# A change to a kernel

A Trainium2 kernel in raw Bass. Each change is traced through the code before it is run; then its result is given, and at the end why.

## The inputs

From the reference program:

~~~python
kernel_name = 'mk_hybrid_d1_jaxref_r8_d1c295'
~~~

The reference program's inputs, by name, type and shape:

~~~text
L0_attn_a_x: float32 [16, 256, 128]
L0_attn_a_Wq: float32 [128, 128]
L0_attn_a_Wk: float32 [128, 128]
L0_attn_a_Wv: float32 [128, 128]
L0_attn_a_Wff: float32 [128, 128]
L0_attn_a_bff: float32 [128]
L0_attn_b_Wq: float32 [128, 128]
L0_attn_b_bq: float32 [128]
L0_attn_b_Wk: float32 [128, 128]
L0_attn_b_bk: float32 [128]
L0_attn_b_Wv: float32 [128, 128]
L0_attn_b_bv: float32 [128]
L0_attn_b_Wo: float32 [128, 128]
L0_attn_b_bo: float32 [128]
L0_attn_b_scale: float32 [1]
L0_ffn_wg: float32 [8, 128]
L0_ffn_bg: float32 [8]
L0_ffn_Wgate: float32 [8, 512, 128]
L0_ffn_Wup: float32 [8, 512, 128]
L0_ffn_Wdown: float32 [8, 128, 512]
~~~

## The kernel

This version passes the check below. Parts that the changes do not touch are left out, as marked.

~~~python
from contextlib import ExitStack
import numpy as np
import concourse.bass as bass
from concourse import mybir
F32 = mybir.dt.float32
F32R = mybir.dt.float32r
BF16 = mybir.dt.bfloat16
I32 = mybir.dt.int32
ACT = mybir.ActivationFunctionType
ALU = mybir.AluOpType
AX = mybir.AxisListType
B, S, D = 16, 256, 128
HEADS = 16
DH = D // HEADS
TOKENS = B * S
P = 128
TILES = TOKENS // P
QUAD = 4
GROUPS = HEADS // QUAD
HALVES = 2
H_TOKENS = TOKENS // HALVES
H_TILES = TILES // HALVES
STEPS = B * GROUPS // HALVES
ROUNDS = H_TILES // QUAD
ROW = 32
SHIFT_ROW = 3 * DH
EXPERTS = 8
HIDDEN = 512
CHUNKS = HIDDEN // P
SLOT_TILES = 2 * H_TILES + EXPERTS
EPS = 1e-5
AHEAD = 2
MASKED = -100000.0
THETA = 10000.0
Q_SCALE_A = float(1.0 / np.sqrt(np.float32(D)))
BIG = 3.0e38
C_IDENT = 0
C_TRI = C_IDENT + P
C_COS = C_TRI + P
C_SIN = C_COS + S
C_KBIAS = C_SIN + S
C_RANK = C_KBIAS + 1
C_START = C_RANK + EXPERTS
C_QMASK = C_START + SLOT_TILES
C_KEEP = C_QMASK + 2 * P
C_KMASK = 0
C_PERM = 2 * P
N_PERM = 4 * GROUPS * P
C_STAGED = C_PERM + N_PERM
def at_least(engine, semaphore, value):
    if not (isinstance(value, int) and value <= 0):
        engine.wait_ge(semaphore, value)
def pipelined(engine, body, first, n, steps, unroll):
    assert first % unroll == 0 and (n - first) % unroll == 0
    for t in range(first):
        body(t, t % unroll)
    with engine.Fori(0, (n - first) // unroll) as turn:
        for u in range(unroll):
            body(turn * unroll + (first + u), u)
    for t in range(n, steps):
        body(t, t % unroll)
class Hybrid:
    def __init__(self, nc, ctx, dram):
# ... lines 64 to 80 left out
        self.eps4 = sb("eps4", [P, 1])
        self.stack = [sb(f"stack{i}", [P, 2 * S], F32R) for i in range(GROUPS)]
        self.q_shifted = [sb(f"q_shifted{i}", [P, S], F32R) for i in range(2)]
        self.row_max = [sb(f"row_max{i}", [P, 2, QUAD, ROW]) for i in range(2)]
        self.v_ones = [sb(f"v_ones{g}", [P, 2, QUAD, ROW]) for g in range(GROUPS)]
        self.out_t = [sb(f"out_t{i}", [P, S]) for i in range(2)]
        self.junk = self.sb("junk", [P, QUAD, P + S], BF16)
# ... lines 88 to 106 left out
        self.PS = ctx.enter_context(nc.psum_tensor("PS", [P, 8, 512], F32))
        self.x_slots, self.y_slots = (
            [nc.dram_tensor(f"{n}_slots{h}", (SLOT_TILES * P, D), F32, kind="Internal").ap()
# ... lines 110 to 113 left out
    def sb(self, name, shape, dt=F32):
        return self.ctx.enter_context(self.nc.sbuf_tensor(name, shape, dt))
    def sem(self, name):
        self.used.append(self.nc.alloc_semaphore(name))
        return self.used[-1]
    def fresh_semaphores(self):
        self.nc.clear_and_free_semaphores(self.used)
        self.nc.all_engine_barrier()
        self.used = []
    def setup(self):
# ... lines 124 to 128 left out
        W = EXPERTS * HIDDEN
# ... lines 130 to 138 left out
        with nc.Block() as block:
            @block.sync
            def _(sp):
                for i in range(3):
                    sp.dma_start(pieces[i][0], d[pieces[i][2]][:, pieces[i][3]]).then_inc(raw[i], 16)
                sp.dma_start(table, d["staged"]).then_inc(staged, 16)
                sp.dma_start(self.consts[:, :], d["consts"]).then_inc(loaded, 16)
                sp.dma_start(self.X[:, 0:H_TILES, :], x[:, 0:H_TILES, :]).then_inc(loaded, 16)
                for n, w in self.w_att.items():
                    sp.dma_start(w[:, :], d[f"w_{n}"]).then_inc(loaded, 16)
                sp.dma_start(self.w_route[:, :], d["w_route"]).then_inc(loaded, 16)
                sp.dma_start(self.w_down[:, :], d["w_down"]).then_inc(loaded, 16)
                sp.wait_ge(lo_ready, 1)
                sp.dma_start(pieces[3][0], d[pieces[3][2]][:, pieces[3][3]]).then_inc(raw[3], 16)
                sp.wait_ge(cleared, 1)
                blank = self.row_max[0][:, :, :, :].rearrange("p q j r -> p (q j r)")
                for h in range(HALVES):
                    rows = self.x_slots[h].rearrange("(p c r) d -> p c (r d)", p=P, r=2)
                    sp.dma_start(rows, blank.unsqueeze(1).to_broadcast((P, SLOT_TILES // 2, 2 * D)))\
                      .then_inc(zeroed, 16)
                sp.wait_ge(lo_ready, 3)
                sp.dma_start(self.X[:, H_TILES:, :], x[:, H_TILES:, :]).then_inc(loaded, 16)
                sp.wait_ge(loaded, 16 * (n_loads + 1))
                sp.wait_ge(zeroed, 16 * HALVES)
            @block.scalar
            def _(act):
                n = 0
                for name, b in self.bias.items():
                    src = d[f"bias_{name}"]
                    if name == "scale":
                        src = src.rearrange("(o n) -> o n", o=1).to_broadcast((P, 1))
                    else:
                        src = src.rearrange("(p o) -> p o", o=1)
                    act.dma_start(b[:, :], src).then_inc(small, 16)
                    n += 16
                for name, r in self.rows.items():
                    act.dma_start(r[:, :], d[f"rows_{name}"].rearrange("(o n) -> o n", o=1)
                                  .to_broadcast((P, D))).then_inc(small, 16)
                    n += 16
                act.dma_start(self.b_route[:, :], d["b_route"].rearrange("(o n) -> o n", o=1)
                              .to_broadcast((P, EXPERTS))).then_inc(small, 16)
                for i, (at, parts, _, cols) in enumerate(pieces):
                    act.wait_ge(raw[i], 16)
                    act.activation(parts[0][:, cols], at, ACT.Copy).then_inc(hi_ready, 1)
                act.wait_ge(small, n + 16)
            @block.gpsimd
            def _(pool):
                for i in range(2):
                    pool.memset(self.row_max[i][:, :, :, :], 0.0).then_inc(cleared, 1)
                for g in range(GROUPS):
                    pool.memset(self.v_ones[g][:, :, :, :], 0.0).then_inc(ones_set, 1)
                    pool.wait_ge(ones_set, g + 1)
                    pool.memset(self.v_ones[g][:, :, :, DH:DH + 1], 1.0)
                pool.memset(self.ones[:, :], 1.0)
                pool.memset(self.eps4[:, :], EPS / 4)
                for cols in self.tile_cols:
                    pool.memset(cols[:, :], 0)
            @block.vector
            def _(dve):
                for i, (at, parts, _, cols) in enumerate(pieces):
                    dve.wait_ge(hi_ready, i + 1)
                    dve.tensor_tensor(parts[1][:, cols], at, parts[0][:, cols].bitcast(F32), ALU.subtract)\
                       .then_inc(lo_ready, 1)
                dve.wait_ge(staged, 16)
                dve.tensor_copy(self.perm[:, :], table[:, C_PERM:C_PERM + N_PERM])
                dve.tensor_copy(self.key_mask[:, :], table[:, C_KMASK:C_KMASK + 2 * P])
                dve.wait_ge(loaded, 16 * n_loads)
                dve.tensor_copy(self.ident_b[:, :], self.ident)
    def norm_sems(self, tag):
        return {n: self.sem(f"{tag}_{n}") for n in
                ("stats_done", "var_done", "root_done", "newton_done", "xn_done")}
    def carry_wait(self, dve, j=0):
        dve.memset(self.carrier[:, j:j + 1], 0.0)
# ... lines 212 to 219 left out
    def norm_root(self, act, i, u, s):
        act.wait_ge(s["var_done"], QUAD * i + QUAD)
        act.activation(self.root[u][:, :], self.mean_var[u][:, :, 1], ACT.Sqrt,
                       bias=self.eps4[:, :], scale=0.25).then_inc(s["root_done"], 1)
    def norm_rows(self, dve, i, u, s, xn, base):
# ... lines 225 to 236 left out
        for j in range(QUAD):
            dve.tensor_scalar(xn[:, j, :], self.X[:, base + QUAD * i + j, :], self.mean_var[u][:, j, 0:1],
                              self.rstd[u][:, j:j + 1], ALU.subtract, ALU.mult).then_inc(s["xn_done"], 1)
    def ring(self, at, n, *dims):
        out = []
        for i in range(2):
            v = self.scratch[:, at + i * n:at + (i + 1) * n]
            if dims:
                v = v.rearrange("p (t d) -> p t d", t=dims[0])
            out.append(v)
        return out
    def project(self, tag, half, rotary, pool_job=None):
        nc, PS = self.nc, self.PS
        base = half * H_TILES
        s = self.norm_sems(tag)
        xT_done, xT_ready, proj_done, v_done, hi_ready, rot_done, qk_used, v_used = (
            self.sem(f"{tag}_{n}") for n in ("xT_done", "xT_ready", "proj_done", "v_done", "hi_ready",
                                             "rot_done", "qk_used", "v_used"))
        xn = self.ring(0, 512, QUAD)
        xT = self.ring(1024, 512)
        turned = [self.scratch[:, 2048 + 512 * i:2560 + 512 * i] for i in range(2)]
        part = [self.scratch[:, 3072 + 512 * i:3584 + 512 * i] for i in range(2)]
        kinds = ("q", "k", "qs", "ks") if rotary else ("q", "k")
        L = "b" if rotary else "a"
        T_BANK, V_BANK = 0, 7
        bank = {"q": 1, "k": 2, "qs": 3, "ks": 4}
        hi = {"q": self.q_hi, "k": self.k_hi}
        lo = {"q": self.q_lo, "k": self.k_lo}
        cols = lambda i: bass.ds(i * 512, 512)
        with nc.Block() as block:
            if pool_job is not None:
                block.gpsimd(pool_job)
            @block.vector
            def _(dve):
                def rotate(i):
                    for n, kind in enumerate(("q", "k")):
                        at_least(dve, rot_done, 6 * i + 3 * n)
                        for m, (src, trig) in enumerate(((kind, C_COS), (kind + "s", C_SIN))):
                            dve.wait_ge(proj_done, len(kinds) * i + kinds.index(src) + 1)
                            dve.scalar_tensor_tensor(
                                out=part[m].rearrange("p (b s) -> p b s", b=2),
                                in0=PS[:, bank[src], :].rearrange("p (b s) -> p b s", b=2),
                                scalar=self.bias[src][:, 0:1],
                                in1=self.consts[:, trig:trig + S].unsqueeze(1).to_broadcast((P, 2, S)),
                                op0=ALU.add, op1=ALU.mult).then_inc(rot_done, 1)
                        dve.wait_ge(rot_done, 6 * i + 3 * n + 2)
                        at_least(dve, qk_used, 2 * i + n - 1)
                        dve.tensor_tensor(turned[n], part[0], part[1], ALU.add)\
                           .then_inc(rot_done, 1)
                def low_parts(i):
                    for n, kind in enumerate(("q", "k")):
                        dve.wait_ge(hi_ready, 2 * i + n + 1)
                        value = turned[n] if rotary else PS[:, bank[kind], :]
                        scale = (self.bias["scale"][:, 0:1] if rotary else Q_SCALE_A) if kind == "q" else 1.0
                        dve.scalar_tensor_tensor(out=lo[kind][:, cols(i)], in0=value, scalar=scale,
                                                 in1=hi[kind][:, cols(i)].bitcast(F32), op0=ALU.mult,
                                                 op1=ALU.subtract).then_inc(qk_used, 1)
                def body(t, u):
                    if not (isinstance(t, int) and t >= ROUNDS):
                        self.norm_stats(dve, t, u, s, base)
                    if not (isinstance(t, int) and t < 1):
                        i = t - 1
                        if rotary:
                            rotate(i)
                        low_parts(i)
                        if rotary:
                            dve.wait_ge(v_done, i + 1)
                            dve.tensor_tensor(self.work[:, bass.ds(QUAD * i + base, QUAD), :],
                                              PS[:, V_BANK, :].rearrange("p (t d) -> p t d", t=QUAD),
                                              self.rows["b_v"][:, :].unsqueeze(1).to_broadcast((P, QUAD, D)),
                                              ALU.add).then_inc(v_used, 1)
                    if not (isinstance(t, int) and t >= ROUNDS):
                        self.norm_rows(dve, t, u, s, xn[u], base)
                pipelined(dve, body, 2, ROUNDS, ROUNDS + 1, 2)
            @block.tensor
            def _(pe):
                def body(i, u):
                    pe.wait_ge(s["xn_done"], QUAD * i + QUAD)
                    at_least(pe, xT_ready, i)
                    for j in range(QUAD):
                        mm = pe.transpose(PS[:, T_BANK, j * P:(j + 1) * P], xn[u][:, j, :], self.ident)
                    mm.then_inc(xT_done, 1)
                    pe.wait_ge(xT_ready, i + 1)
                    at_least(pe, qk_used, 2 * i)
                    for kind in kinds:
                        pe.matmul(PS[:, bank[kind], :], self.w_att[f"{L}_{kind}"][:, :], xT[u],
                                  start=True, stop=True).then_inc(proj_done, 1)
                    at_least(pe, v_used, i)
                    for j in range(QUAD):
                        mm = pe.matmul(PS[:, V_BANK, j * D:(j + 1) * D], xT[u][:, j * P:(j + 1) * P],
                                       self.w_att[f"{L}_v"][:, :], start=True, stop=True)
                    mm.then_inc(v_done, 1)
                pipelined(pe, body, 2, ROUNDS, ROUNDS, 2)
            @block.scalar
            def _(act):
                def body(t, u):
                    if not (isinstance(t, int) and t >= ROUNDS):
                        self.norm_root(act, t, u, s)
                    if not (isinstance(t, int) and t < 1):
                        i = t - 1
                        for n, kind in enumerate(("q", "k")):
                            if rotary:
                                act.wait_ge(rot_done, 6 * i + 3 * n + 3)
                            else:
                                act.wait_ge(proj_done, 2 * i + n + 1)
                            value = turned[n] if rotary else PS[:, bank[kind], :]
                            scale = (self.bias["scale"][:, 0:1] if rotary else Q_SCALE_A) if kind == "q" else 1.0
                            act.activation(hi[kind][:, cols(i)], value, ACT.Copy, scale=scale)\
                               .then_inc(hi_ready, 1)
                        if not rotary:
                            act.wait_ge(v_done, i + 1)
                            act.activation(self.work[:, bass.ds(QUAD * i + base, QUAD), :],
                                           PS[:, V_BANK, :].rearrange("p (t d) -> p t d", t=QUAD),
                                           ACT.Copy).then_inc(v_used, 1)
                    if not (isinstance(t, int) and t >= ROUNDS):
                        act.wait_ge(xT_done, t + 1)
                        act.activation(xT[u], PS[:, T_BANK, :], ACT.Copy).then_inc(xT_ready, 1)
                pipelined(act, body, 2, ROUNDS, ROUNDS + 1, 2)
    def attend(self, tag, half, causal):
        nc, PS = self.nc, self.PS
        base = half * H_TILES
        (stack_done, stack_ready, score_done, max_ready, shift_done, q_ready, scoreT_done, probs_ready,
         pv_done, outT_ready, out_done, rec_ready, out_used, v_ready) = (
            self.sem(f"{tag}_{n}") for n in
            ("stack_done", "stack_ready", "score_done", "max_ready", "shift_done", "q_ready",
             "scoreT_done", "probs_ready", "pv_done", "outT_ready", "out_done", "rec_ready",
             "out_used", "v_ready"))
        probs = [self.scratch[:, 2048 * i:2048 * (i + 1)].rearrange("p (j n) -> p j n", j=QUAD)
                 for i in range(2)]
        KEYS_BANK, SCORE_BANK, PV_BANK, STACK_BANK = 0, 4, 6, 7
        per_head = 2 if causal else 1
        left = P if causal else 0
        def exists(t, late):
            return not isinstance(t, int) or 0 <= t - late < STEPS
        with nc.Block() as block:
            @block.tensor
            def _(pe):
                def stack_parts(t, g):
                    at_least(pe, stack_ready, 2 * t)
                    at_least(pe, q_ready, t - 1)
                    tokens = bass.ds((t - g) * (S // GROUPS), S)
                    for n, parts in enumerate(((self.q_hi, self.q_lo), (self.k_hi, self.k_lo))):
                        for m, part in enumerate(parts):
                            c = ((2 * n + m) * GROUPS + g) * P
                            mm = pe.matmul(PS[:, STACK_BANK, n * S:(n + 1) * S], self.perm[:, c:c + P],
                                           part[:, tokens], start=(m == 0), stop=(m == 1))
                    mm.then_inc(stack_done, 1)
                def scores(s, g, j):
                    at_least(pe, max_ready, per_head * (QUAD * s + j - 1))
                    out = PS[:, SCORE_BANK + j % 2, :]
                    r = slice(ROW * j, ROW * j + ROW)
                    for q in range(2):
                        mm = pe.matmul(out[:, q * S:(q + 1) * S], self.stack[g][r, q * P:(q + 1) * P],
                                       self.stack[g][r, S:2 * S], start=True, stop=True,
                                       skip_group_check=True)
                    mm.then_inc(score_done, 1)
                def shifts(s, g):
                    pe.wait_ge(max_ready, per_head * QUAD * (s + 1))
                    for q in range(2):
                        mm = pe.transpose(PS[:, STACK_BANK, q * P:(q + 1) * P],
                                          self.row_max[g % 2][:, q, :, :].rearrange("p j r -> p (j r)"),
                                          self.ident)
                    mm.then_inc(shift_done, 1)
                def scores_t(s, g, part):
                    at_least(pe, probs_ready, 2 * s + part - 1)
                    for j in (2 * part, 2 * part + 1):
                        out = PS[:, KEYS_BANK + j, :]
                        r = slice(ROW * j, ROW * j + ROW)
                        for k in range(2):
                            at = (1 - k) * S
                            mm = pe.matmul(out[:, at:at + S], self.stack[g][r, S + k * P:S + (k + 1) * P],
                                           self.q_shifted[g % 2][r, :], start=(k == 0),
                                           stop=(k == 1 and not causal), skip_group_check=True)
                        if causal:
                            mm = pe.matmul(out[:, P:3 * P], self.ident_b[:, :], self.key_mask[:, :],
                                           start=False, stop=True, skip_group_check=True)
                    mm.then_inc(scoreT_done, 1)
                def products(s, g, k):
                    skip = left if k == 1 else 0
                    at = (1 - k) * S + skip
                    for j in range(QUAD):
                        mm = pe.matmul(PS[ROW * j:ROW * j + ROW, PV_BANK, skip:S],
                                       self.v_ones[g][:, k, j, :], probs[g % 2][:, j, at:at + S - skip],
                                       start=(k == 0), stop=(k == 1), skip_group_check=True)
                    if k == 1:
                        mm.then_inc(pv_done, 1)
                def body(t, g):
                    g1, g2, g3 = ((g - late) % GROUPS for late in (1, 2, 3))
                    if exists(t, 1):
                        pe.wait_ge(stack_ready, 2 * t)
                        scores(t - 1, g1, 0)
                    if exists(t, 3):
                        pe.wait_ge(q_ready, t - 2)
                        scores_t(t - 3, g3, 0)
                    if exists(t, 5):
                        pe.wait_ge(outT_ready, t - 4)
                        for q in range(2):
                            mm = pe.transpose(PS[:, PV_BANK, S + q * P:S + (q + 1) * P],
                                              self.out_t[g1 % 2][:, q * P:(q + 1) * P], self.ident)
                        mm.then_inc(out_done, 1)
                    if exists(t, 2):
                        shifts(t - 2, g2)
                    if exists(t, 1):
                        scores(t - 1, g1, 1)
                    if exists(t, 3):
                        scores_t(t - 3, g3, 1)
                    if exists(t, 1):
                        scores(t - 1, g1, 2)
                    if exists(t, 0):
                        stack_parts(t, g)
                    if exists(t, 4):
                        pe.wait_ge(probs_ready, 2 * (t - 3))
                        pe.wait_ge(v_ready, t - 3)
                        at_least(pe, out_used, t - 4)
                        products(t - 4, g, 0)
                    if exists(t, 1):
                        scores(t - 1, g1, 3)
                    if exists(t, 4):
                        products(t - 4, g, 1)
                pipelined(pe, body, 8, STEPS, STEPS + 5, 4)
            @block.scalar
            def _(act):
                def body(t, g):
                    if exists(t, 5):
                        act.wait_ge(pv_done, t - 4)
                        at_least(act, out_done, t - 6)
                        act.activation(self.out_t[(g - 1) % 2][:, :], PS[:, PV_BANK, 0:S], ACT.Copy)\
                           .then_inc(outT_ready, 1)
                    if exists(t, 3):
                        s = t - 3
                        for part in range(2):
                            act.wait_ge(scoreT_done, 2 * s + part + 1)
                            at_least(act, pv_done, s - 1)
                            act.activation(probs[(g - 3) % 2][:, 2 * part:2 * part + 2, left:2 * S],
                                           PS[:, KEYS_BANK + 2 * part:KEYS_BANK + 2 * part + 2, left:2 * S],
                                           ACT.Exp).then_inc(probs_ready, 1)
                    if exists(t, 0):
                        act.wait_ge(stack_done, t + 1)
                        at_least(act, scoreT_done, 2 * (t - 3))
                        act.activation(self.stack[g][:, 0:S], PS[:, STACK_BANK, 0:S], ACT.Copy)\
                           .then_inc(stack_ready, 1)
                        act.activation(self.stack[g][:, S:2 * S], PS[:, STACK_BANK, S:2 * S], ACT.Identity,
                                       bias=self.consts[:, C_KBIAS:C_KBIAS + 1]).then_inc(stack_ready, 1)
                pipelined(act, body, 8, STEPS, STEPS + 5, 4)
            @block.vector
            def _(dve):
                def maxima(s, g, j):
                    dve.wait_ge(score_done, QUAD * s + j + 1)
                    out = PS[:, SCORE_BANK + j % 2, :]
                    to = self.row_max[g % 2]
                    if not causal:
                        dve.tensor_reduce(to[:, :, j, SHIFT_ROW:SHIFT_ROW + 1],
                                          out.rearrange("p (q k) -> p q k", q=2),
                                          AX.X, ALU.max).then_inc(max_ready, 1)
                        return
                    self.carry_wait(dve, j)
                    junk = self.junk[:, j, :]
                    dve.tensor_tensor_reduce(junk[:, 0:P], out[:, 0:P], self.q_mask[:, P:2 * P], 1.0, -BIG,
                                             ALU.add, ALU.max, to[:, 0, j, SHIFT_ROW:SHIFT_ROW + 1])\
                       .then_inc(max_ready, 1)
                    dve.tensor_tensor_reduce(junk[:, P:P + S], out[:, S:2 * S], self.q_mask, 1.0, -BIG, ALU.add,
                                             ALU.max, to[:, 1, j, SHIFT_ROW:SHIFT_ROW + 1])\
                       .then_inc(max_ready, 1)
                def body(t, g):
                    g1, g2 = ((g - late) % GROUPS for late in (1, 2))
                    if exists(t, 1):
                        maxima(t - 1, g1, 0)
                    if exists(t, 5):
                        s = t - 5
                        dve.wait_ge(out_done, s + 1)
                        rows = PS[:, PV_BANK, S:2 * S].rearrange("p (q j r) -> p q j r", q=2, j=QUAD)
                        dve.reciprocal(self.rec_den[:, :, :], rows[:, :, :, DH]).then_inc(rec_ready, 1)
                        dve.wait_ge(rec_ready, s + 1)
                        batch2 = (s - g1) // 2 if isinstance(s, int) else (t - (g1 + 5)) // 2
                        out = self.work[:, bass.ds(batch2 + base, 2), ROW * g1:ROW * g1 + ROW]\
                            .rearrange("p q (j d) -> p q j d", j=QUAD)
                        dve.tensor_tensor(out, rows[:, :, :, 0:DH],
                                          self.rec_den[:, :, :].unsqueeze(3).to_broadcast((P, 2, QUAD, DH)),
                                          ALU.mult).then_inc(out_used, 1)
                    if exists(t, 2):
                        dve.wait_ge(shift_done, t - 1)
                        dve.tensor_tensor(self.q_shifted[g % 2][:, :], self.stack[g2][:, 0:S].bitcast(F32),
                                          PS[:, STACK_BANK, 0:S], ALU.subtract).then_inc(q_ready, 1)
                    if exists(t, 1):
                        maxima(t - 1, g1, 1)
                    if exists(t, 1):
                        maxima(t - 1, g1, 2)
                        maxima(t - 1, g1, 3)
                pipelined(dve, body, 8, STEPS, STEPS + 5, 4)
            @block.gpsimd
            def _(pool):
                def body(s, g):
                    at_least(pool, pv_done, s - 3)
                    tiles = bass.ds((s - g) // 2 + base, 2)
                    pool.tensor_copy(self.v_ones[g][:, :, :, 0:DH],
                                     self.work[:, tiles, ROW * g:ROW * g + ROW]
                                     .rearrange("p q (j d) -> p q j d", j=QUAD)).then_inc(v_ready, 1)
                pipelined(pool, body, 4, STEPS, STEPS, 4)
    def finish(self, tag, half):
        nc, PS = self.nc, self.PS
        L = tag[0]
        base = half * H_TILES
        s = self.norm_sems(tag + "_f")
        (att_copied, aT_done, aT_ready, o_done, o_used, x_ready, xT_done, xT_ready, lg_done, lg_used,
         kept0, kept1) = (
            self.sem(f"{tag}_f_{n}") for n in
            ("att_copied", "aT_done", "aT_ready", "o_done", "o_used", "x_ready", "xT_done", "xT_ready",
             "lg_done", "lg_used", "kept0", "kept1"))
        kept = [kept0, kept1]
        att = self.ring(0, 512, QUAD)
        aT = self.ring(1024, 512)
        xn = self.ring(2048, 512, QUAD)
        xT = self.ring(3072, 512)
        AT_BANK, O_BANK, XT_BANK, LG_BANK = 0, 1, 3, 4
        def stages(t):
            if isinstance(t, int):
                return t < ROUNDS, t >= 1
            return True, True
        with nc.Block() as block:
            @block.gpsimd
            def _(pool):
                def body(i, u):
                    at_least(pool, aT_done, i - 1)
                    pool.tensor_copy(att[u], self.work[:, bass.ds(QUAD * i + base, QUAD), :])\
                        .then_inc(att_copied, 1)
                pipelined(pool, body, 2, ROUNDS, ROUNDS, 2)
            @block.tensor
            def _(pe):
                def body(t, u):
                    one, two = stages(t)
                    if one:
                        pe.wait_ge(att_copied, t + 1)
                        at_least(pe, aT_ready, t)
                        for j in range(QUAD):
                            mm = pe.transpose(PS[:, AT_BANK, j * P:(j + 1) * P], att[u][:, j, :], self.ident)
                        mm.then_inc(aT_done, 1)
                        pe.wait_ge(aT_ready, t + 1)
                        at_least(pe, o_used, t - 1)
                        for j in range(QUAD):
                            mm = pe.matmul(PS[:, O_BANK + u, j * D:(j + 1) * D], aT[u][:, j * P:(j + 1) * P],
                                           self.w_att[f"{L}_o"][:, :], start=True, stop=True)
                        mm.then_inc(o_done, 1)
                    if two:
                        i = t - 1
                        pe.wait_ge(s["xn_done"], QUAD * i + QUAD)
                        at_least(pe, xT_ready, i)
                        for j in range(QUAD):
                            mm = pe.transpose(PS[:, XT_BANK, j * P:(j + 1) * P], xn[1 - u][:, j, :], self.ident)
                        mm.then_inc(xT_done, 1)
                        pe.wait_ge(xT_ready, i + 1)
                        at_least(pe, lg_used, i)
                        for j in range(QUAD):
                            mm = pe.matmul(PS[:, LG_BANK, j * EXPERTS:(j + 1) * EXPERTS],
                                           xT[1 - u][:, j * P:(j + 1) * P], self.w_route[:, :],
                                           start=True, stop=True)
                        mm.then_inc(lg_done, 1)
                pipelined(pe, body, 2, ROUNDS, ROUNDS + 1, 2)
            @block.scalar
            def _(act):
                def body(t, u):
                    one, two = stages(t)
                    if one:
                        act.wait_ge(aT_done, t + 1)
                        act.activation(aT[u], PS[:, AT_BANK, :], ACT.Copy).then_inc(aT_ready, 1)
                    if two:
                        i = t - 1
                        act.wait_ge(xT_done, i + 1)
                        act.activation(xT[1 - u], PS[:, XT_BANK, :], ACT.Copy).then_inc(xT_ready, 1)
                    if one:
                        self.norm_root(act, t, u, s)
                pipelined(act, body, 2, ROUNDS, ROUNDS + 1, 2)
            @block.vector
            def _(dve):
                def body(t, u):
                    one, two = stages(t)
                    if one:
                        X4 = self.X[:, bass.ds(QUAD * t + base, QUAD), :]
                        dve.wait_ge(o_done, t + 1)
                        dve.tensor_tensor(X4, PS[:, O_BANK + u, :].rearrange("p (t d) -> p t d", t=QUAD),
                                          X4, ALU.add).then_inc(o_used, 1)
                        dve.wait_ge(o_used, t + 1)
                        dve.tensor_tensor(X4, X4, self.rows[f"{L}_o"][:, :].unsqueeze(1)
                                          .to_broadcast((P, QUAD, D)), ALU.add).then_inc(x_ready, 1)
                        dve.wait_ge(x_ready, t + 1)
                        self.norm_stats(dve, t, u, s, base)
                    if two:
                        i = t - 1
                        dve.wait_ge(lg_done, i + 1)
                        dve.tensor_tensor(self.logits[:, bass.ds(QUAD * i + base, QUAD), :],
                                          PS[:, LG_BANK, 0:QUAD * EXPERTS].rearrange("p (t e) -> p t e", t=QUAD),
                                          self.b_route[:, :].unsqueeze(1).to_broadcast((P, QUAD, EXPERTS)),
                                          ALU.add).then_inc(lg_used, 1)
                    if one:
                        at_least(dve, kept[u], 8 * (t - u) if not isinstance(t, int) else 16 * (t // 2))
                        self.norm_rows(dve, t, u, s, xn[u], base)
                pipelined(dve, body, 2, ROUNDS, ROUNDS + 1, 2)
            @block.sync
            def _(sp):
                def body(i, u):
                    sp.wait_ge(s["xn_done"], QUAD * i + QUAD)
                    sp.dma_start(self.work[:, bass.ds(QUAD * i + base, QUAD), :], xn[u]).then_inc(kept[u], 16)
                pipelined(sp, body, 2, ROUNDS, ROUNDS, 2)
                for k in kept:
                    sp.wait_ge(k, 16 * (ROUNDS // 2))
    def route(self, tag, half):
        nc, PS = self.nc, self.PS
        done, counted, exp_in, exp_out = (
            self.sem(f"{tag}_r_{n}") for n in ("done", "counted", "exp_in", "exp_out"))
        N = H_TILES * EXPERTS
        big = [self.scratch[:, N * i:N * (i + 1)].rearrange("p (t e) -> p t e", e=EXPERTS)
               for i in range(10)]
        mask1, mask2, picked, tmp, tmp2, total, run0, run1, place, _unused = big
        at = 10 * N
        vec = [self.scratch[:, at + H_TILES * i:at + H_TILES * (i + 1)] for i in range(8)]
        m1, m2, mx, diff, ratio, one_plus, pos, _v = vec
        at += 8 * H_TILES
        eight = [self.scratch[:, at + EXPERTS * i:at + EXPERTS * (i + 1)] for i in range(8)]
        e_cnt, e_a, e_b, e_c, e_base, e_end, e_x, e_y = eight
        at += 8 * EXPERTS
        cmp = self.scratch[:, at:at + SLOT_TILES * EXPERTS].rearrange("p (i e) -> p i e", e=EXPERTS)
        at += SLOT_TILES * EXPERTS
        cnt = self.scratch[:, at:at + SLOT_TILES]
        ints, cols_of = (self.tile_cols[half][:, AHEAD:AHEAD + n] for n in (EXPERTS, SLOT_TILES))
        mine = slice(half * H_TILES, (half + 1) * H_TILES)
        wide = lambda v: v.unsqueeze(2).to_broadcast((P, H_TILES, EXPERTS))
        per_tile = lambda v: v.unsqueeze(1).to_broadcast((P, H_TILES, EXPERTS))
        rank = self.consts[:, C_RANK:C_RANK + EXPERTS]
        starts = self.consts[:, C_START:C_START + SLOT_TILES]
        with nc.Block() as block:
            @block.vector
            def _(dve):
                count = [0]
                def then(ins):
                    count[0] += 1
                    ins.then_inc(done, 1)
                    dve.wait_ge(done, count[0])
                def best(values, best_value, mask):
                    then(dve.tensor_reduce(best_value, values, AX.X, ALU.max))
                    then(dve.tensor_tensor(tmp, values, wide(best_value), ALU.is_equal))
                    then(dve.tensor_tensor(tmp2, tmp, per_tile(rank), ALU.mult))
                    then(dve.tensor_reduce(mx, tmp2, AX.X, ALU.max))
                    then(dve.tensor_tensor(mask, tmp2, wide(mx), ALU.is_equal))
                best(self.logits[:, mine, :], m1, mask1)
                then(dve.scalar_tensor_tensor(out=place, in0=mask1, scalar=-BIG, in1=self.logits[:, mine, :],
                                              op0=ALU.mult, op1=ALU.add))
                best(place, m2, mask2)
                then(dve.tensor_tensor(picked, mask1, mask2, ALU.add))
                dve.tensor_tensor(diff, m2, m1, ALU.subtract).then_inc(exp_in, 1)
                dve.wait_ge(counted, 2)
                then(dve.tensor_copy(total, PS[:, 1, 0:N].rearrange("p (t e) -> p t e", e=EXPERTS)))
                src, dst = total, run0
                k = 1
                while k < H_TILES:
                    then(dve.tensor_copy(dst[:, 0:k, :], src[:, 0:k, :]))
                    then(dve.tensor_tensor(dst[:, k:H_TILES, :], src[:, k:H_TILES, :], src[:, 0:H_TILES - k, :],
                                           ALU.add))
                    src, dst = dst, (run1 if dst is run0 else run0)
                    k *= 2
                then(dve.tensor_scalar(e_cnt, src[:, H_TILES - 1, :], float(P - 1), None, ALU.add))
                then(dve.tensor_copy(ints, e_cnt))
                shift = P.bit_length() - 1
                then(dve.tensor_scalar(ints, ints, shift, shift, ALU.arith_shift_right,
                                       ALU.logical_shift_left))
                then(dve.tensor_copy(e_a, ints))
                cur, nxt, k = e_a, e_b, 1
                while k < EXPERTS:
                    then(dve.tensor_copy(nxt[:, 0:k], cur[:, 0:k]))
                    then(dve.tensor_tensor(nxt[:, k:EXPERTS], cur[:, k:EXPERTS], cur[:, 0:EXPERTS - k],
                                           ALU.add))
                    cur, nxt = nxt, (e_c if nxt is e_b else e_b)
                    k *= 2
                then(dve.tensor_tensor(e_base, cur, e_a, ALU.subtract))
                then(dve.tensor_tensor(place, src, total, ALU.subtract))
                then(dve.tensor_tensor(place, place, per_tile(e_base), ALU.add))
                then(dve.tensor_tensor(place, place, PS[:, 0, 0:N].rearrange("p (t e) -> p t e", e=EXPERTS),
                                       ALU.add))
                for mask, slot in ((mask1, self.slot[0]), (mask2, self.slot[1])):
                    then(dve.tensor_tensor(tmp, place, mask, ALU.mult))
                    then(dve.tensor_reduce(pos, tmp, AX.X, ALU.add))
                    then(dve.tensor_copy(slot[:, mine], pos))
                then(dve.tensor_tensor(cmp, cur.unsqueeze(1).to_broadcast((P, SLOT_TILES, EXPERTS)),
                                       starts.unsqueeze(2).to_broadcast((P, SLOT_TILES, EXPERTS)),
                                       ALU.is_le))
                then(dve.tensor_reduce(cnt, cmp, AX.X, ALU.add))
                then(dve.tensor_scalar(cnt, cnt, float(EXPERTS - 1), float(HIDDEN), ALU.min, ALU.mult))
                then(dve.tensor_copy(cols_of, cnt))
                dve.wait_ge(exp_out, 1)
                then(dve.tensor_scalar(one_plus, ratio, 1.0, None, ALU.add))
                then(dve.reciprocal(self.gate[0][:, mine], one_plus))
                then(dve.tensor_tensor(self.gate[1][:, mine], self.gate[0][:, mine], ratio, ALU.mult))
            @block.tensor
            def _(pe):
                flat = picked.rearrange("p t e -> p (t e)")
                pe.wait_ge(done, 12)
                pe.matmul(PS[:, 0, 0:N], self.tri, flat, start=True, stop=True).then_inc(counted, 1)
                pe.matmul(PS[:, 1, 0:N], self.ones[:, :], flat, start=True, stop=True).then_inc(counted, 1)
            @block.scalar
            def _(act):
                act.wait_ge(exp_in, 1)
                act.activation(ratio, diff, ACT.Exp).then_inc(exp_out, 1)
# ... lines 737 to 746 left out
    def gather(self, tag, half, rows):
        DEEP = 4
# ... lines 749 to 776 left out
    def experts(self, tag, half, pool_job):
        nc, PS = self.nc, self.PS
# ... lines 779 to 783 left out
        LOADS = 4
        loaded, stored = [self.sem(f"{tag}_e_loaded{i}") for i in range(LOADS)], [stored0, stored1]
        xs = [self.scratch[:, P * i:P * (i + 1)] for i in range(LOADS)]
        xT = [[self.stack[2 * i + k][:, 0:P] for k in range(2)] for i in range(2)]
        w_gate, w_up = self.w_gate, self.w_up
        sg = self.ring(512, 512)
# ... lines 790 to 792 left out
        XT_BANK, GATE_BANK, UP_BANK, HT_BANK, Y_BANK = 0, 1, 3, 5, 7
        N = SLOT_TILES
        LATE = 4
        slot_rows = lambda t: bass.ds(t * P, P)
        x_slots, y_slots = self.x_slots[half], self.y_slots[half]
        def stages(t):
            if isinstance(t, int):
                return t < N, 1 <= t <= N, t >= 2
            return True, True, True
        with nc.Block() as block:
            @block.sync
            def _(sp):
                def body(t, v):
                    if not (isinstance(t, int) and t >= N):
                        at_least(sp, xT_done, t - LOADS + 1)
                        sp.dma_start(xs[v], x_slots[slot_rows(t), :]).then_inc(loaded[v], 16)
                    if not (isinstance(t, int) and t < LATE):
                        i = t - LATE
                        k = (v - LATE) % 2
                        sp.wait_ge(y_ready, i + 1)
                        sp.dma_start(y_slots[slot_rows(i), :], ys[k]).then_inc(stored[k], 16)
                pipelined(sp, body, LATE, N, N + LATE, LOADS)
                for st in stored:
                    sp.wait_ge(st, 16 * (N // 2))
# ... lines 817 to 819 left out
            def _(pe):
                cols = [None]
                def body(t, v):
                    one, two, three = stages(t)
                    u = v % 2
                    if v == 0:
                        _, cols[0] = nc.values_load_multi_w_load_instructions(
                            self.tile_cols[half][0:1, bass.ds(t, 5)], engines=[nc.tensor.engine],
                            min_val=0, max_val=(EXPERTS - 1) * HIDDEN,
                            skip_runtime_bounds_check_because="route() clamps them")
                    e_new, e_old = cols[0][v + 1], cols[0][v]
                    if one:
                        pe.wait_ge(loaded[v], 4 * (t - v) + 16)
                        at_least(pe, xT_ready, 2 * t)
                        pe.transpose(PS[:, XT_BANK, 0:P], xs[v], self.ident).then_inc(xT_done, 1)
                    if three:
                        i = t - 2
                        pe.wait_ge(h_ready, i + 1)
                        at_least(pe, hT_ready, i - 1)
                        for c in range(CHUNKS):
                            mm = pe.transpose(PS[:, HT_BANK + u, c * P:(c + 1) * P],
                                              hid[u][:, c * P:(c + 1) * P], self.ident)
                        mm.then_inc(hT_done, 1)
                    if two:
                        i = t - 1
                        pe.wait_ge(xT_ready, 2 * i + 2)
                        for w, bank, free, done in ((w_gate, GATE_BANK, silu_ready, gate_done),
                                                    (w_up, UP_BANK, h_ready, up_done)):
                            at_least(pe, free, i - 1)
                            for n, (a, b) in enumerate(((1, 0), (0, 1), (0, 0))):
                                mm = pe.matmul(PS[:, bank + 1 - u, :], xT[1 - u][a],
                                               w[b][:, bass.ds(e_new, HIDDEN)],
                                               start=(n == 0), stop=(n == 2))
                            mm.then_inc(done, 1)
                    if three:
                        pe.wait_ge(hT_ready, t - 1)
                        at_least(pe, y_ready, t - 2)
                        for c in range(CHUNKS):
                            mm = pe.matmul(PS[:, Y_BANK, 0:D], hT[u][:, c * P:(c + 1) * P],
                                           self.w_down[:, bass.ds(e_old + c * D, D)],
                                           start=(c == 0), stop=(c == CHUNKS - 1))
                        mm.then_inc(y_done, 1)
                pipelined(pe, body, 4, N, N + 2, 4)
            @block.scalar
            def _(act):
                def body(t, u):
                    one, two, three = stages(t)
                    if three:
                        i = t - 2
                        act.wait_ge(hT_done, i + 1)
                        act.activation(hT[u], PS[:, HT_BANK + u, :], ACT.Copy).then_inc(hT_ready, 1)
                    if two:
                        i = t - 1
                        act.wait_ge(gate_done, i + 1)
                        act.activation(sg[1 - u], PS[:, GATE_BANK + 1 - u, :], ACT.Silu)\
                           .then_inc(silu_ready, 1)
                pipelined(act, body, 4, N, N + 2, 2)
            @block.vector
            def _(dve):
                def body(t, u):
                    one, two, three = stages(t)
                    if one:
                        dve.wait_ge(xT_done, t + 1)
                        dve.tensor_copy(xT[u][0], PS[:, XT_BANK, 0:P]).then_inc(xT_ready, 1)
                        dve.wait_ge(xT_ready, 2 * t + 1)
                        dve.tensor_tensor(xT[u][1], PS[:, XT_BANK, 0:P], xT[u][0].bitcast(F32),
                                          ALU.subtract).then_inc(xT_ready, 1)
                    if two:
                        i = t - 1
                        dve.wait_ge(silu_ready, i + 1)
                        dve.wait_ge(up_done, i + 1)
                        dve.tensor_tensor(hid[1 - u], PS[:, UP_BANK + 1 - u, :], sg[1 - u], ALU.mult)\
                           .then_inc(h_ready, 1)
                    if three:
                        i = t - 2
                        at_least(dve, stored[u], 8 * (t - u) - 16 if not isinstance(t, int) else 16 * (i // 2))
                        dve.wait_ge(y_done, i + 1)
                        dve.tensor_copy(ys[u], PS[:, Y_BANK, 0:D]).then_inc(y_ready, 1)
                pipelined(dve, body, 4, N, N + 2, 2)
    def combine(self, tag, half):
        nc = self.nc
        DEEP = 8
# ... lines 902 to 907 left out
            def _(pool):
                for n in range(H_TILES):
                    t = first + n
                    at_least(pool, x_done, n - DEEP + 1)
                    for k in range(2):
                        pool.indirect_dma_start(
                            y[n % DEEP][k], None, self.y_slots[half],
                            bass.IndirectOffsetOnAxis(ap=self.slot[k][:, t:t + 1], axis=0))\
                            .then_inc(gathered[n % DEEP], 16)
            @block.vector
            def _(dve):
                for n in range(H_TILES):
                    t = first + n
                    dve.wait_ge(gathered[n % DEEP], 32 * (n // DEEP + 1))
                    for k, step in enumerate((half_done, x_done)):
                        dve.scalar_tensor_tensor(out=self.X[:, t, :], in0=y[n % DEEP][k],
                                                 scalar=self.gate[k][:, t:t + 1], in1=self.X[:, t, :],
                                                 op0=ALU.mult, op1=ALU.add).then_inc(step, 1)
                        if k == 0:
                            dve.wait_ge(half_done, n + 1)
            @block.sync
            def _(sp):
                out = self.dram["out"].rearrange("(t p) d -> p t d", p=P)
                sp.dma_start(out[:, 0:first, :], self.X[:, 0:first, :]).then_inc(out_done, 16)
                for i in range(ROUNDS):
                    sp.wait_ge(x_done, QUAD * (i + 1))
                    t = slice(first + QUAD * i, first + QUAD * (i + 1))
                    sp.dma_start(out[:, t, :], self.X[:, t, :]).then_inc(out_done, 16)
                sp.wait_ge(out_done, 16 * (ROUNDS + 1))
def build(nc, dram):
    with ExitStack() as ctx:
        k = Hybrid(nc, ctx, dram)
        k.setup()
        for layer, causal in (("a", False), ("b", True)):
            for half in range(HALVES):
                tag = f"{layer}{half}"
                job = k.scatter(f"{layer}0", 0) if half == 1 else \
                    (k.gather("a1", 1, k.y_rows) if layer == "b" else None)
                k.project(tag, half, rotary=causal, pool_job=job)
                k.attend(tag + "_s", half, causal)
# ... lines 948 to 954 left out
def constants():
# ... lines 956 to 962 left out
    keep[:, C_SIN:C_SIN + S] = np.sin(angle) * np.where(p % 2 == 0, -1, 1)[:, None]
    keep[:, C_KBIAS] = p % ROW == SHIFT_ROW
    keep[:, C_RANK:C_RANK + EXPERTS] = EXPERTS - np.arange(EXPERTS)
    keep[:, C_START:C_START + SLOT_TILES] = np.arange(SLOT_TILES) * P
# ... lines 967 to 970 left out
    for n, blocks in enumerate(((0, 1), (2,), (0, 2), (1,))):
        for g in range(GROUPS):
            for j in range(QUAD):
                for b in blocks:
                    for d in range(DH):
                        staged[DH * (QUAD * g + j) + d,
                               C_PERM + (n * GROUPS + g) * P + ROW * j + DH * b + d] = 1
    return keep, staged
def kernel(**inputs):
# ... lines 980 to 1004 left out
    dram = {n: nc.dram_tensor(f"in_{n}", v.shape, _mybir.dt.from_np(v.dtype), kind="ExternalInput").ap()
            for n, v in arrays.items()}
    dram["out"] = nc.dram_tensor("out", (TOKENS, D), F32, kind="ExternalOutput").ap()
# ... lines 1008 to 1011 left out
~~~

## The check

Each version is built for the chip and then run in the instruction-level simulator with its race detector on. The run must end, and the outputs must be finite and agree with the reference within bounds. A version can fail by a data race, a semaphore race, a deadlock, NaN or inf, wrong values, a read of memory that it has not written, or a refusal by the build. The simulator fills memory that was never written with NaN and refuses most reads of bytes that still belong to an earlier tile.

## Change 1, to the kernel above

~~~diff
--- before.py
+++ after.py
@@ -411,48 +411,46 @@
                             mm = pe.matmul(out[:, P:3 * P], self.ident_b[:, :], self.key_mask[:, :],
                                            start=False, stop=True, skip_group_check=True)
                     mm.then_inc(scoreT_done, 1)
-                def products(s, g, k):
-                    skip = left if k == 1 else 0
-                    at = (1 - k) * S + skip
-                    for j in range(QUAD):
-                        mm = pe.matmul(PS[ROW * j:ROW * j + ROW, PV_BANK, skip:S],
-                                       self.v_ones[g][:, k, j, :], probs[g % 2][:, j, at:at + S - skip],
-                                       start=(k == 0), stop=(k == 1), skip_group_check=True)
-                    if k == 1:
-                        mm.then_inc(pv_done, 1)
+                def products(s, g):
+                    for k in range(2):
+                        skip = left if k == 1 else 0
+                        at = (1 - k) * S + skip
+                        for j in range(QUAD):
+                            mm = pe.matmul(PS[ROW * j:ROW * j + ROW, PV_BANK, skip:S],
+                                           self.v_ones[g][:, k, j, :], probs[g % 2][:, j, at:at + S - skip],
+                                           start=(k == 0), stop=(k == 1), skip_group_check=True)
+                    mm.then_inc(pv_done, 1)
                 def body(t, g):
                     g1, g2, g3 = ((g - late) % GROUPS for late in (1, 2, 3))
+                    if exists(t, 2):
+                        shifts(t - 2, g2)
                     if exists(t, 1):
                         pe.wait_ge(stack_ready, 2 * t)
                         scores(t - 1, g1, 0)
                     if exists(t, 3):
                         pe.wait_ge(q_ready, t - 2)
                         scores_t(t - 3, g3, 0)
+                    if exists(t, 1):
+                        scores(t - 1, g1, 1)
                     if exists(t, 5):
                         pe.wait_ge(outT_ready, t - 4)
                         for q in range(2):
                             mm = pe.transpose(PS[:, PV_BANK, S + q * P:S + (q + 1) * P],
                                               self.out_t[g1 % 2][:, q * P:(q + 1) * P], self.ident)
                         mm.then_inc(out_done, 1)
-                    if exists(t, 2):
-                        shifts(t - 2, g2)
                     if exists(t, 1):
-                        scores(t - 1, g1, 1)
+                        scores(t - 1, g1, 2)
                     if exists(t, 3):
                         scores_t(t - 3, g3, 1)
-                    if exists(t, 1):
-                        scores(t - 1, g1, 2)
                     if exists(t, 0):
                         stack_parts(t, g)
+                    if exists(t, 1):
+                        scores(t - 1, g1, 3)
                     if exists(t, 4):
                         pe.wait_ge(probs_ready, 2 * (t - 3))
                         pe.wait_ge(v_ready, t - 3)
                         at_least(pe, out_used, t - 4)
-                        products(t - 4, g, 0)
-                    if exists(t, 1):
-                        scores(t - 1, g1, 3)
-                    if exists(t, 4):
-                        products(t - 4, g, 1)
+                        products(t - 4, g)
                 pipelined(pe, body, 8, STEPS, STEPS + 5, 4)
             @block.scalar
             def _(act):
@@ -499,8 +497,13 @@
                        .then_inc(max_ready, 1)
                 def body(t, g):
                     g1, g2 = ((g - late) % GROUPS for late in (1, 2))
+                    if exists(t, 2):
+                        dve.wait_ge(shift_done, t - 1)
+                        dve.tensor_tensor(self.q_shifted[g % 2][:, :], self.stack[g2][:, 0:S].bitcast(F32),
+                                          PS[:, STACK_BANK, 0:S], ALU.subtract).then_inc(q_ready, 1)
                     if exists(t, 1):
                         maxima(t - 1, g1, 0)
+                        maxima(t - 1, g1, 1)
                     if exists(t, 5):
                         s = t - 5
                         dve.wait_ge(out_done, s + 1)
@@ -513,12 +516,6 @@
                         dve.tensor_tensor(out, rows[:, :, :, 0:DH],
                                           self.rec_den[:, :, :].unsqueeze(3).to_broadcast((P, 2, QUAD, DH)),
                                           ALU.mult).then_inc(out_used, 1)
-                    if exists(t, 2):
-                        dve.wait_ge(shift_done, t - 1)
-                        dve.tensor_tensor(self.q_shifted[g % 2][:, :], self.stack[g2][:, 0:S].bitcast(F32),
-                                          PS[:, STACK_BANK, 0:S], ALU.subtract).then_inc(q_ready, 1)
-                    if exists(t, 1):
-                        maxima(t - 1, g1, 1)
                     if exists(t, 1):
                         maxima(t - 1, g1, 2)
                         maxima(t - 1, g1, 3)
~~~

### Trace

**Step 1. The hunks, in order.**
- `products(s, g, k)` becomes `products(s, g)` with an inner loop over k. It touches PV_BANK (6), `v_ones[g]`, `probs[g % 2]` and `pv_done`.
- PE `body`: `shifts(t - 2, g2)` moves to the top of the trip, ahead of `pe.wait_ge(stack_ready, 2 * t)`. It touches STACK_BANK (7) columns 0:256, `row_max`, `max_ready` and `shift_done`.
- PE `body`: `scores(…, 1)` moves before the `out_t` transposes, `scores(…, 2)` moves before `scores_t(…, 1)`, and `scores(…, 3)` comes before both halves of `products`. Banks 4, 5, 0 to 3, and 6.
- DVE `body`: the `q_shifted` subtract moves to the top, and `maxima(…, 1)` moves before the `out_done` block. It touches `shift_done`, `q_ready`, bank 7, bank 6, `rec_den` and `work`.

**Step 2. `products`.** The eight matmuls keep their order: k=0 with start for the four j, then k=1 with stop. `mm.then_inc(pv_done, 1)` sits after the k loop, so it fires once per s, on the last k=1 matmul. Formerly `scores(…, 3)` ran between the halves, in bank 5, so removing it leaves the accumulation in bank 6 unchanged. The waits on `probs_ready`, `v_ready` and `out_used` still precede both halves. This place is sound.

**Step 3. Who owns bank 7 when `shifts` now runs?** The writers are `stack_parts(t)`, columns 0:512, and `shifts`, columns 0:256. The readers are ACT's two activations (`PS[:, STACK_BANK, 0:S]` and `S:2 * S`), each adding one to `stack_ready`, and the DVE subtract, which adds to `q_ready`.

In the old order at trip t, `pe.wait_ge(stack_ready, 2 * t)` came first, showing that ACT had copied out the stacks 0 to t-1. Only then did the transposes of `shifts(t - 2)` overwrite columns 0:256. In the new order `shifts` comes first, and its own wait is only `pe.wait_ge(max_ready, per_head * QUAD * (s + 1))`.

**Step 4. Is ACT's read of bank 7 implied by that `max_ready` value?** Layer a, half 0, `per_head` = 1, by hand:
- PE trip 0: `stack_parts(0, 0)`, `stack_done` = 1.
- ACT trip 0: waits `stack_done` 1, copies both halves, `stack_ready` = 2.
- PE trip 1: waits `stack_ready` 2, then `scores(0, 0, 0)`, `scores(0, 0, 1)` and `scores(0, 0, 2)`. Next comes `stack_parts(1, 1)`, whose own wait is `stack_ready` 2; it writes bank 7 and gives `stack_done` = 2. Last is `scores(0, 0, 3)`, `score_done` = 4.
- ACT trip 1: waits `stack_done` 2, reads bank 7 columns 0:256 and then 256:512, `stack_ready` = 3, then 4.
- DVE trip 1: maxima 0 to 3 of s = 0, `max_ready` = 4.
- PE trip 2: `shifts(0, …)` waits `max_ready` 4 and transposes into bank 7 columns 0:128 and 128:256. Only afterwards does PE wait for `stack_ready` 4.

`max_ready` 4 shows that PE passed `scores(0, 0, 3)` and that DVE reduced it. DVE's maxima wait only on `score_done`. Neither chain passes through ACT's copy of stack 1, so nothing orders ACT's reads of bank 7 before the transposes' writes to it.

**Step 5. Could another wait close it in a later trip?** Trip t = 9: before `shifts(7)`, the last PE waits of trip 8 are `probs_ready` 10, `v_ready` 5, `out_used` 4, `q_ready` 7 in `stack_parts`, and `stack_ready` 16. The needed value is `stack_ready` 18. ACT's order in trip 8 is the `out_t` copy for s = 3, two Exp activations for s = 5, then the copies of stack 8. PE's `probs_ready` 10 covers s up to 4 only, which is before these copies. `outT_ready` 4 in trip 8 comes from the start of ACT's trip 8, again before them. So the gap stays open in the steady loop. It is also likely to be hit there, since ACT has two large Exp instructions ahead of the copies.

Last trips: at t = STEPS + 1 = 33 no `stack_parts(32)` exists, but `shifts(31)` follows a trip that had no new stack, so that one is harmless. The trip t = 32 still conflicts with stack 31.

**Step 6. What the overlap does.** ACT reads and TensorE writes the same bytes in columns 0:256. While ACT reads columns 256:512, the accesses are disjoint but lie in the same bank and quadrants. The Trainium skill's PSUM page says a TensorE write against a ScalarE read in one bank and quadrant is not arbitrated and raises a collision, disjoint columns included. If the transposes land first, `stack[g]` would receive row maxima as q values.

**Step 7. DVE's reordering: does it hang?** DVE trip 2 begins with `dve.wait_ge(shift_done, t - 1)`, value 1. PE gives it at the start of trip 2, needing `max_ready` 4, finished in DVE trip 1. Then `scores(1, …, 0)` waits 3 and `scores(1, …, 1)` waits 4, both already met. `scores(1, …, 2)` waits 5, from maxima 0, and `scores(1, …, 3)` waits 6. At t = 5, `out_done` 1 comes after `scores(4, …, 1)`, which needs `max_ready` 16, already given. DVE reaches that wait after maxima 0 and 1 of s = 4, whose scores precede it on PE. `scores_t` waits `q_ready` t-2, satisfied a trip earlier. No cycle appears.

**Step 8. `q_shifted` reuse.** At trip t DVE writes `q_shifted[t % 2]`; the last reader with that parity is `scores_t(t - 4)` in PE trip t-1. `shift_done` = t-1 is raised by a later PE transpose, and the Trainium skill's TensorE page says matmuls complete in program order, so the reads are over. `self.stack[g2]` holds stack t-2, covered by `stack_ready` 2(t-1), waited on by PE in trip t-1 before that `shift_done`. This is ordered.

**Step 9. PV bank.** The `out_t` transposes still wait `outT_ready` t-4, and DVE reads under `out_done`. `products` waits `out_used` t-4, which is raised after DVE's last read of s = t-5. Bank 6 holds.

**Step 10. Weighing.** One fault remains: the early `shifts` writes bank 7 without `stack_ready` for the stack of trip t-1. It is first met at trip 2 of the first `attend`, and no printed wait closes it. The ordering is missing on every schedule, so the race detector should report it before any wrong number is compared. The forecast is a data race between PE's transposes and ACT's copies out of STACK_BANK.

Verdict before the run: it fails with a data race (chance of passing: 3 in 100).

### Result

The version failed with a data race.

~~~text
PsumBankConflict: PSUM bank conflict (core 0): PE WRITE(PS) and the earlier Activation READ(PS) both use PSUM bank 7, partitions 0-31, and nothing orders them: the earlier instruction is Activation instruction #37 and engine PE is only synchronized with Activation instructions through #35.
Prior Instruction I-1061 : ACT Activation out=[dt.float32r@stack1_set+256:[[512, 128], [1, 256]]] in=[dt.float32@PS_set+3840:[[4096, 128], [1, 256]], dt.float32@consts_set+768:[[1073, 128], [1, 1]], 1, 0] func=ActivationFunctionType.Identity  update:S[a0_s_stack_ready]++1
Current Instruction I-428 :  PE Matmult wait:S[a0_s_max_ready]>=4 out=[dt.float32@PS_set+3584:[[4096, 128], [1, 128]]] in=[dt.float32@consts_set:[[1073, 128], [1, 128]], dt.float32@row_max0_set:[[256, 128], [1, 128]]] start_tensor_calc=True stop_tensor_calc=True is_transpose=True tile_size=(128, 128) tile_position=(0, 0) 
~~~

## Trying a fix

Step 4 found this fault: I-428 is the first transpose of `shifts(0)`, released by `a0_s_max_ready` 4 alone; I-1061, Activation #37, reads stack 1 from bank 7, and PE knows only #35. A repair must put `stack_ready` 2 * t ahead of `shifts`.

~~~diff
--- before.py
+++ after.py
@@ -423,8 +423,9 @@
                 def body(t, g):
                     g1, g2, g3 = ((g - late) % GROUPS for late in (1, 2, 3))
+                    if exists(t, 1):
+                        pe.wait_ge(stack_ready, 2 * t)
                     if exists(t, 2):
                         shifts(t - 2, g2)
                     if exists(t, 1):
-                        pe.wait_ge(stack_ready, 2 * t)
                         scores(t - 1, g1, 0)
                     if exists(t, 3):
~~~

At trip 2 PE now waits for `stack_ready` 4, raised by I-1061 itself, before I-428. At trip 33 the wait is absent, but trip 32 already required 64. ACT's copies in trip t-1 need only `scoreT_done`, `pv_done` and `out_done` counts that PE raises before trip t, so no cycle arises. No count changes. The moved subtract stays ordered by `shift_done`, and `stack_parts` still waits for `q_ready`. A hidden second fault is the remaining, small risk. Chance of passing: 95 in 100.

The patched version passed the check.

The run confirms that the wait cures the fault in the simulator; the patched version was not run on a chip. It gives up only the chance for `shifts(t - 2, g2)` to start before ACT has copied out stack t-1. "need only `scoreT_done`, `pv_done` and `out_done`" is false: the copies also wait on `stack_done`, which PE raises in trip t-1. "must" is too strong: a `stack_ready` wait in DVE before the last `maxima` would also order them.

## Why change 1 failed

The Trainium skill's PSUM page decides it: TensorE and ScalarE may not use one bank and quadrant at once, even at disjoint columns. The chip does not arbitrate, and colliding readers mostly get wrong data, so on a chip ACT's copies of the stack could be wrong whenever the accesses overlap in time. Before the change, `pe.wait_ge(stack_ready, 2 * t)` stood ahead of `shifts` and covered both of ACT's copies.

The trace in hindsight. The forecast of a data race was right. Steps 3 and 4 decided it, by following `max_ready` back through DVE and PE and finding no copy of stack 1 by ACT on that path. Step 6 foresaw the kind of pair that was reported, with disjoint columns in one bank. The recount holds in step 5 (needed `stack_ready` 18, held 16) and in step 7 (waits 3, 4, 5, 6, with `per_head` 1).

The patched version keeps the new order of `scores`, `products` and the DVE subtract. Its pass bears out steps 2, 7, 8 and 9 in the simulator: no hang, and no race over `q_shifted` or bank 6.

To carry over. When an instruction is moved up past a semaphore wait that stood before a neighbour, check whether that wait also guarded what the moved instruction touches. In PSUM, count other engines' reads and writes at disjoint columns of the same bank and quadrant too.
